# A change to a kernel

A Trainium2 kernel in raw Bass. Each change is traced through the code before it is run; then its result is given, and at the end why.

## The inputs

From the reference program:

~~~python
kernel_name = 'mk_early_fusion_d1_tok_img256_r4_7dc271'
~~~

The reference program's inputs, by name, type and shape:

~~~text
x: float32 [32, 64, 64, 3]
txt: float32 [32, 77, 64]
L0_tok_fc0_w: float32 [3, 64]
L0_tok_fc0_b: float32 [64]
L0_tok_w1r: float32 [4, 64, 64, 16, 16]
L0_tok_w1i: float32 [4, 64, 64, 16, 16]
L0_tok_w2r: float32 [4, 64, 64, 16, 16]
L0_tok_w2i: float32 [4, 64, 64, 16, 16]
L0_tok_pw_w: float32 [4, 64, 64]
L0_tok_pw_b: float32 [4, 64]
L0_tok_gamma: float32 [4, 64]
L0_tok_beta: float32 [4, 64]
L0_tok_fc1_w: float32 [64, 128]
L0_tok_fc1_b: float32 [128]
L0_tok_fc2_w: float32 [128, 1]
L0_tok_fc2_b: float32 [1]
L0_attn_Wqkv: float32 [64, 1536]
L0_attn_bqkv: float32 [1536]
L0_attn_W0: float32 [512, 64]
L0_attn_b0: float32 [64]
L0_ffn_gate_w: float32 [64, 16]
L0_ffn_gate_b: float32 [16]
L0_ffn_w1: float32 [16, 64, 128]
L0_ffn_w2: float32 [16, 64, 128]
L0_ffn_w3: float32 [16, 128, 64]
~~~

## The kernel

This version passes the check below. Parts that the changes do not touch are left out, as marked.

~~~python
import numpy as np
import concourse.bass as bass
from concourse import mybir
from contextlib import ExitStack
IMG, SIDE, CH, WIDTH, LAYERS = 32, 64, 3, 64, 4
M1, M2 = 16, 16
PAIRS = IMG // 2
PX = SIDE * SIDE
KY, KX = 2 * M1, M2
MODES = KY * KX
CHUNKS = 8
CM = MODES // CHUNKS
WP = MODES // 16
HIDDEN1 = 128
TXT, D = 77, 64
SEQ = SIDE + TXT
TOK = IMG * SEQ
EPS = 1e-5
def dft_constants():
# ... lines 20 to 38 left out
    parts = [ident, f1.reshape(128, 64), none, f2.reshape(128, 64), none, i1, avg, i2.reshape(128, 256)]
    return np.concatenate(parts, axis=1).astype(np.float32)
NCONST = 128 + 128 + 128 + 256 + 128 + 256
def build_fno(nc, small, x6, fc0, fc0T, fc0b, wmix, pwT, pwb, gamma, beta, consts, z_d, X_d, G_d, layers=LAYERS):
# ... lines 43 to 45 left out
    with ctx:
        def sb(name, shape, dt=f32):
            return ctx.enter_context(nc.sbuf_tensor(name, shape, dt))
        def sem(name):
            return ctx.enter_context(nc.semaphore(name))
# ... lines 51 to 60 left out
        P = [ctx.enter_context(nc.psum_tensor(f"P{i}", [128, 512], f32)) for i in range(8)]
# ... lines 62 to 85 left out
        rstd, std = small[:, 14:15], small[:, 15:16]
        fc0b4k = small[:, 24:25]
        tmp = small[:, 26:28]
        eps_c, minus = small[:, 28:29], small[:, 29:30]
        S = {n: sem(n) for n in (
# ... lines 91 to 95 left out
            "pe_phase", "act_phase", "dve_phase", "pool_phase", "chain", "pStat", "eStat", "sAggr", "sVar", "sRstd",
            "x0_load", "dbg")}
        zl = [[sem(f"zl{u}{q}") for q in range(4)] for u in range(2)]
        xl = [sem(f"xl{u}") for u in range(4)]
        gl = [sem(f"gl{u}") for u in range(2)]
        xst = [sem(f"xst{u}") for u in range(2)]
        x0st = [sem(f"x0st{u}") for u in range(4)]
        gst = [sem(f"gst{u}") for u in range(2)]
        yst = [sem(f"yst{u}") for u in range(2)]
# ... lines 105 to 109 left out
        def plane_by_kx(X, r, lo, n):
            return X.rearrange("p (k r y x) -> p r x k y", r=3, k=CHUNKS, x=KX)[:, r, lo:lo + n]
# ... lines 112 to 134 left out
        def over_steps(eng, body, last=PAIRS // 2 + 1):
# ... lines 136 to 156 left out
        def _(sp):
# ... lines 158 to 166 left out
            for h in range(2):
                o = slice(h * 64, h * 64 + 64)
# ... lines 169 to 177 left out
            def layer_parameters(l):
                for h in range(2):
                    o = slice(h * 64, h * 64 + 64)
                    sp.dma_start(wbd[o, o], pwT[l]).then_inc(S["s_parload"], 16)
                    for dst, src in ((pwb_c, pwb), (gam_c, gamma), (bet_c, beta)):
                        sp.dma_start(dst[o, :], src[l]).then_inc(S["s_parload"], 16)
# ... lines 184 to 204 left out
            def inv_loads(l, first):
# ... lines 206 to 208 left out
                def step(t, u, q):
                    a = At(t, u, q, 0)
                    inner = not isinstance(a.pair, int)
                    if q == 0 and a.ok:
                        if inner:
                            sp.wait_ge(S["pI1"], l * 64 + a.pair * 4 - 4)
                        for v in range(2):
                            for h in range(2):
                                dst = Gt[u][v * 64:v * 64 + 64, :].rearrange("p (k h o) -> p h k o", h=2, o=WIDTH)[:, h]
                                sp.dma_start(dst, G_s[h, a.t, u, :, :, v]).then_inc(gl[u], 16)
# ... lines 219 to 226 left out
                    o = slice(q * 1024, q * 1024 + 1024)
# ... lines 228 to 235 left out
            def fwd_loads(l):
                enter(sp, "sp", 3 * l)
                def step(t, u, q):
# ... lines 239 to 243 left out
                    o = slice(q * 1024, q * 1024 + 1024)
# ... lines 245 to 261 left out
        def _(pool):
# ... lines 263 to 270 left out
            for b in range(PAIRS):
# ... lines 272 to 275 left out
                nc.gpsimd.tensor_tensor(plane(X, 0), plane(X, 2), minus.rearrange("p (a b) -> p a b", a=1).broadcast_to([128, CHUNKS, CM]), ALU.mult).then_inc(S["a0_neg"], 1)
# ... lines 277 to 279 left out
            def inv(l, rows):
                enter(pool, "pool", 3 * l + 2)
                def step(t, u, q):
                    a = At(t, u, q, 4)
                    if a.ok:
                        pool.wait_ge(S["z_hi"], l * 64 + a.s + 1)
                        nc.gpsimd.tensor_tensor(zparts[0:rows, a.q % 2, 1, :], zbuf[a.par][0:rows, a.q * 1024:a.q * 1024 + 1024],
                                                zparts[0:rows, a.q % 2, 0, :], ALU.subtract).then_inc(S["z_split"], 1)
# ... lines 288 to 296 left out
        def _(pe):
            nc.tensor.nop().then_inc(S["pF2"], 1)
            pe.wait_ge(S["s_const"], 32)
            pe.wait_ge(S["x0_load"], 16)
            def tr(out, in_):
                n = in_.shape[0]
                return nc.tensor.matmul(out, in_, ident[0:n, 0:n], start=True, stop=True, is_transpose=True)
            for kind, g, h in A0:
                if kind == "T1":
                    if g:
                        pe.wait_ge(S["a0_ev"], a0_count("T1", g - 1, h))
                    for i in range(4):
                        o = g * 1024 + h * 512 + i * 128
                        last = tr(P[h][:, i * 128:i * 128 + 96], xall[:, o:o + 128])
# ... lines 311 to 316 left out
                elif kind == "T2":
                    pe.wait_ge(S["a0_ev"], a0_count("F1", 3) if g < 2 else a0_count("T2", g - 2))
                    for i in range(4):
                        last = tr(P[g % 2][:, i * 128:i * 128 + 96], A1[0][0:96, (4 * g + i) * 128:(4 * g + i) * 128 + 128])
# ... lines 321 to 353 left out
            def inv(l, first):
# ... lines 355 to 362 left out
                def step(t, u, q):
                    a = At(t, u, q, 5)
                    if a.ok:
                        wait(pe, "eI1", l * 64 + a.pair * 4 + 4)
                        wait(pe, "eT3", l * 64 + a.s - 1 if not first or not isinstance(a.s, int) else a.s - 1)
                        for i in range(4):
                            j = 4 * a.q + i
                            last = tr(P[2 + a.q % 2][:, i * 128:i * 128 + 128], Ai[a.par][:, j * 128:j * 128 + 128])
# ... lines 371 to 380 left out
                    if a.ok:
                        pe.wait_ge(S["z_split"], l * 64 + a.s + 1)
                        pe.wait_ge(S["eT3"], l * 64 + a.s + 1)
                        for h in range(2):
                            bank = P[4 + 2 * (a.q % 2) + h]
                            wait(pe, "eY", l * 128 + a.s * 2 + h - 3)
                            zh, zlow = (zparts[0:rows, a.q % 2, part, h * 512:h * 512 + 512] for part in range(2))
                            nc.tensor.matmul(bank[:, :], pwh[0:rows, :], zh, start=True, stop=False)
                            nc.tensor.matmul(bank[:, :], pwl[0:rows, :], zh, start=False, stop=False)
                            nc.tensor.matmul(bank[:, :], pwh[0:rows, :], zlow, start=False, stop=False)
                            for i in range(2):
                                half = bank[:, i * 256:i * 256 + 256]
# ... lines 393 to 401 left out
            def fwd(l):
                enter(pe, "pe", 3 * l)
                def step(t, u, q):
                    a = At(t, u, q, 2)
                    if a.ok:
                        wait(pe, "z_gelu", (l - 1) * 64 + a.s + 1)
                        for h in range(2):
                            wait(pe, "eT1", (l - 1) * 128 + a.s * 2 + h - 1)
                            for i in range(4):
                                o = a.q * 1024 + h * 512 + i * 128
                                last = tr(P[h][:, i * 128:i * 128 + 128], zbuf[a.par][:, o:o + 128])
# ... lines 413 to 424 left out
                    if a.ok:
                        wait(pe, "eF1", (l - 1) * 64 + a.pair * 4 + 4)
                        wait(pe, "eT2", (l - 1) * 64 + a.s)
                        for i in range(4):
                            last = tr(P[2][:, i * 128:i * 128 + 128], A1[a.par][:, (4 * a.q + i) * 128:(4 * a.q + i) * 128 + 128])
# ... lines 430 to 447 left out
        def _(act):
            act.wait_ge(S["s_w0"], 36 * 16)
            for b in range(PAIRS):
# ... lines 451 to 453 left out
                nc.scalar.activation(plane(Xs0[b % 4], 1), P[2 * (b % 2)][:, :].rearrange("p (k m) -> p k m", m=CM), ACT.Copy).then_inc(S["a0_re"], 1)
            leave(act, "act")
            def mix(l):
                enter(act, "act", 3 * l + 1)
                for k in range(KY):
# ... lines 459 to 462 left out
                    nc.scalar.activation(Gs[k % 2][0:64, 512:1024], P[n % 4][0:64, :], ACT.Copy).then_inc(S["eMa"], 1)
                leave(act, "act")
            def inv(l, first):
                enter(act, "act", 3 * l + 2)
                def step(t, u, q):
# ... lines 468 to 480 left out
                    if c.ok:
# ... lines 482 to 486 left out
                        nc.scalar.activation(zparts[0:rows, c.q % 2, 0, :], z, ACT.Copy).then_inc(S["z_hi"], 1)
# ... lines 488 to 498 left out
            def fwd(l):
                enter(act, "act", 3 * l)
                def step(t, u, q):
                    a = At(t, u, q, 0)
                    if a.ok:
                        wait(act, zl[a.par][a.q], z_loads_before(l, "A") + a.t * 16 + 16)
                        o = slice(a.q * 1024, a.q * 1024 + 1024)
                        nc.scalar.activation(zbuf[a.par][:, o], zbuf[a.par][:, o], ACT.Gelu, bias=bbi, scale=bsc).then_inc(S["z_gelu"], 1)
                    a = At(t, u, q, 3)
                    if a.ok:
                        act.wait_ge(S["pF1"], (l - 1) * 64 + a.s + 1)
                        nc.scalar.activation(A1[a.par].rearrange("p (k y) -> p y k", y=SIDE)[:, 16 * a.q:16 * a.q + 16],
                                             P[3 + a.q % 2][:, :].rearrange("p (y k) -> p y k", k=2 * KX), ACT.Copy).then_inc(S["eF1"], 1)
                    a = At(t, u, q, 8)
                    if a.ok and a.q % 2 == 1:
# ... lines 514 to 518 left out
                        nc.scalar.activation(plane_by_kx(Xs[a.par], 1, 8 * g, 8), F[:, 0], ACT.Copy)
                        nc.scalar.activation(plane_by_kx(Xs[a.par], 2, 8 * g, 8), F[:, 1], ACT.Copy)
                        nc.scalar.activation(plane_by_kx(Xs[a.par], 0, 8 * g, 8), F[:, 1], ACT.Copy, scale=-1.0).then_inc(S["eF2"], 1)
# ... lines 522 to 533 left out
        def _(dve):
            chained = [0]
            def link(ins):
                chained[0] += 1
                ins.then_inc(S["chain"], 1)
                dve.wait_ge(S["chain"], chained[0])
            dve.wait_ge(S["s_const"], 32)
            link(nc.vector.tensor_copy(i2h[:, :], i2r))
            link(nc.vector.tensor_tensor(i2l[:, :], i2r, i2h[:, :], ALU.subtract))
            nc.vector.nop().then_inc(S["eF2"], 2)
            for n, (kind, g, h) in enumerate(A0):
# ... lines 545 to 547 left out
                if kind == "T1":
                    dst = hT[g % 2][:, h * 512:h * 512 + 512].rearrange("p (i c) -> p i c", c=128)[:, :, 0:96]
                    src = P[h][:, :].rearrange("p (i c) -> p i c", c=128)[:, :, 0:96]
                elif kind == "F1":
                    dst = A1[0][0:96, :].rearrange("p (k y) -> p y k", y=SIDE)[:, 16 * g:16 * g + 16]
                    src = P[3 + g % 2][0:96, :].rearrange("p (y k) -> p y k", k=2 * KX)
                elif kind == "T2":
                    dst = hT2[g % 2][:, 0:512].rearrange("p (i c) -> p i c", c=128)[:, :, 0:96]
                    src = P[g % 2][:, :].rearrange("p (i c) -> p i c", c=128)[:, :, 0:96]
                else:
                    dst = Xx.rearrange("p (r y k) -> p k r y", r=2, k=KX)[:, 4 * g:4 * g + 4]
                    src = P[3 + g % 2][0:96, 0:256].rearrange("p (k r y) -> p k r y", k=4, r=2)
                nc.vector.tensor_copy(dst, src).then_inc(S["a0_ev"], 1)
            dve.wait_ge(S["s_w0"], 36 * 16)
            link(nc.vector.tensor_scalar(fc0b4k, fc0b_c, float(PX), None, ALU.mult))
            for b in range(PAIRS):
# ... lines 564 to 568 left out
                nc.vector.tensor_tensor(Xs0[b % 4][:, CM:CM + 1], Xs0[b % 4][:, CM:CM + 1], fc0b4k, ALU.add).then_inc(S["a0_dc"], 1)
# ... lines 570 to 578 left out
            def inv(l, first):
# ... lines 580 to 586 left out
                if first:
                    nc.vector.tensor_tensor(bias0, P[6][:, 0:1], pwb_c, ALU.add).then_inc(S["eStat"], 1)
# ... lines 589 to 591 left out
                nc.vector.tensor_tensor(pwl[0:rows, :], pw, pwh[0:rows, :], ALU.subtract).then_inc(S["pw_split"], 1)
                def step(t, u, q):
                    a = At(t, u, q, 5)
                    if a.ok:
# ... lines 596 to 600 left out
                        nc.vector.tensor_tensor(atl, P[2 + a.q % 2][:, :], ath, ALU.subtract).then_inc(S["eT3"], 1)
# ... lines 602 to 616 left out
                link(nc.vector.tensor_tensor(e2, mv[:, 0:1], mv[:, 0:1], ALU.mult))
                nc.vector.tensor_tensor(st2[:, 1:2], mv[:, 1:2], e2, ALU.add).then_inc(S["sAggr"], 1)
                dve.wait_ge(S["pStat"], l + 2)
                link(nc.vector.tensor_copy(tmp, P[0][:, 0:2]))
                link(nc.vector.tensor_tensor(e2, tmp[:, 0:1], tmp[:, 0:1], ALU.mult))
                nc.vector.tensor_tensor(e2, tmp[:, 1:2], e2, ALU.subtract).then_inc(S["sVar"], 1)
                dve.wait_ge(S["sRstd"], l + 1)
                link(nc.vector.reciprocal(rstd, std))
                link(nc.vector.tensor_tensor(bsc, rstd, gam_c, ALU.mult))
                link(nc.vector.tensor_tensor(e2, tmp[:, 0:1], bsc, ALU.mult))
                link(nc.vector.tensor_tensor(bbi, bet_c, e2, ALU.subtract))
# ... lines 628 to 652 left out
PER = TOK // ROWS
# ... lines 654 to 656 left out
NT = 376
EXPERTS, HID = 16, 128
def attention_constants():
# ... lines 660 to 662 left out
    order = np.tile(np.arange(EXPERTS, dtype=np.float64), (96, 1))
    ident = np.eye(128)[0:96]
    return np.concatenate([mask, spread, order, ident], axis=1).astype(np.float32)
NACONST = PER + 128 + EXPERTS + 128
# ... lines 667 to 681 left out
        self.par = (u - back) % 2
# ... lines 683 to 686 left out
def build_head(nc, bsc, bbi, z_d, H_d, txt, fc1, fc1b, fc2, fc2b):
# ... lines 688 to 690 left out
    with ctx:
        sb = lambda name, shape, dt=f32: ctx.enter_context(nc.sbuf_tensor(name, shape, dt))
        sem = lambda name: ctx.enter_context(nc.semaphore(name))
# ... lines 694 to 696 left out
        ghi, glo = sb("hgh", [128, 2, 4, 512], f32r), sb("hgl", [128, 2, 4, 512], f32r)
# ... lines 698 to 702 left out
        one = sb("h1", [128, 1])
        ob, ob2 = sb("hob", [32, 512]), sb("hob2", [32, 512])
        P = [ctx.enter_context(nc.psum_tensor(f"HP{i}", [128, 512], f32)) for i in range(8)]
        zeroed, params, text, parts, chain = sem("h_zeroed"), sem("h_params"), sem("h_text"), sem("h_parts"), sem("h_chain")
        z_in = [[sem(f"h_z{u}{q}") for q in range(4)] for u in range(2)]
        h_ready, z_hi, z_split, hid_done, g_ready, g_hi, g_split, out_done, ob_ready, stored = (
            sem("h_" + n) for n in ("ready", "zhi", "zsplit", "hid_done", "g_ready", "ghi", "gsplit", "out_done", "ob_ready", "stored"))
        half_sum = sem("h_half")
# ... lines 711 to 741 left out
        def _(pool):
            nc.gpsimd.memset(f1[:, :, :], 0.0)
            nc.gpsimd.memset(one[:, :], 1.0)
            nc.gpsimd.memset(fz[:, :], 0.0).then_inc(zeroed, 1)
            pool.wait_ge(zeroed, 1)
            def step(t, u, q):
                a = At(t, u, q, 0)
                if a.ok:
# ... lines 750 to 752 left out
                    nc.gpsimd.tensor_tensor(zhi[:, a.q % 2, :], z, one[:, :].broadcast_to([128, 1024]), ALU.mult).then_inc(z_hi, 1)
                    pool.wait_ge(z_hi, a.s + 1)
                    nc.gpsimd.tensor_tensor(zlo[:, a.q % 2, :], z, zhi[:, a.q % 2, :], ALU.subtract).then_inc(z_split, 1)
# ... lines 756 to 773 left out
        def _(pe):
            pe.wait_ge(parts, 1)
            def step(t, u, q):
                a = At(t, u, q, 1)
                if a.ok:
                    pe.wait_ge(z_split, a.s + 1)
                    for k in range(4):
                        h, o = k // 2, (k % 2) * 512
                        hi, lo = zhi[:, a.q % 2, o:o + 512], zlo[:, a.q % 2, o:o + 512]
                        wait(pe, g_ready, a.s * 4 + k - 3)
                        nc.tensor.matmul(P[k][:, :], f1hi[:, h, :], hi, start=True, stop=False)
                        nc.tensor.matmul(P[k][:, :], f1lo[:, h, :], hi, start=False, stop=False)
                        nc.tensor.matmul(P[k][:, :], f1hi[:, h, :], lo, start=False, stop=True).then_inc(hid_done, 1)
                a = At(t, u, q, 3)
                if a.ok:
                    if a.par == 0 and a.q == 0:
                        wait(pe, ob_ready, a.t)
                    for k in range(4):
                        j = (k // 2) * 16 + a.par * 8 + a.q * 2 + k % 2
                        pe.wait_ge(g_split, a.s * 4 + k + 1)
                        nc.tensor.matmul(P[4][0:64, :], fzr[:, 63 - j:127 - j], ghi[:, a.q % 2, k, :],
# ... lines 795 to 800 left out
        def _(dve):
            chained = [0]
            def link(ins):
                chained[0] += 1
                ins.then_inc(chain, 1)
                dve.wait_ge(chain, chained[0])
            dve.wait_ge(params, 80)
            link(nc.vector.tensor_copy(f1hi[:, :, :], f1[:, :, :]))
            link(nc.vector.tensor_tensor(f1lo[:, :, :], f1[:, :, :], f1hi[:, :, :], ALU.subtract))
            link(nc.vector.tensor_copy(fzr[:, :], fz[:, :]))
            nc.vector.tensor_tensor(fzr[:, 95:96], fz[:, 63:64], fzr[:, 63:64], ALU.subtract).then_inc(parts, 1)
            def step(t, u, q):
                a = At(t, u, q, 1)
                if a.ok:
                    for k in range(4):
# ... lines 816 to 818 left out
                        nc.vector.tensor_copy(ghi[:, a.q % 2, k, :], g[:, a.q % 2, k, :]).then_inc(g_hi, 1)
                        dve.wait_ge(g_hi, a.s * 4 + k + 1)
                        nc.vector.tensor_tensor(glo[:, a.q % 2, k, :], g[:, a.q % 2, k, :], ghi[:, a.q % 2, k, :], ALU.subtract).then_inc(g_split, 1)
                a = At(t, u, q, 3)
                if a.ok and a.par == 1 and a.q == 3:
                    dve.wait_ge(out_done, a.t * 8 + 8)
                    wait(dve, stored, a.t * 64)
                    nc.vector.tensor_scalar(ob2[:, :], P[4][32:64, :], bia[0:32, 1:2], None, ALU.add).then_inc(half_sum, 1)
                    dve.wait_ge(half_sum, a.t + 1)
                    nc.vector.tensor_tensor(ob[:, :], P[4][0:32, :], ob2[:, :], ALU.add).then_inc(ob_ready, 1)
            over_pairs_steps(dve, step)
def layernorm(nc, ALU, AX, link, dve, act_sqrt, H, xn, stat, n=PER):
    mean, var, rstd = stat[:, 0:n], stat[:, n:2 * n], stat[:, 2 * n:3 * n]
    Hv = H.rearrange("p (j d) -> p j d", d=D)
    first, second = xn[:, :, 0:D], xn[:, :, D:2 * D]
    def over_d(x):
        return x.rearrange("p (j o) -> p j o", o=1).broadcast_to([ROWS, n, D])
    link(nc.vector.tensor_reduce(mean, Hv, axis=AX.X, op=ALU.add))
    link(nc.vector.tensor_scalar(mean, mean, 1.0 / D, None, ALU.mult))
    link(nc.vector.tensor_tensor(first, Hv, over_d(mean), ALU.subtract))
    link(nc.vector.tensor_tensor(second, first, first, ALU.mult))
    link(nc.vector.tensor_reduce(var, second, axis=AX.X, op=ALU.add))
    act_sqrt(var, rstd)
    link(nc.vector.reciprocal(rstd, rstd))
    link(nc.vector.tensor_tensor(first, first, over_d(rstd), ALU.mult))
    return nc.vector.tensor_copy(second, first)
def build_attention(nc, H, H_d, wqkv, bqkv, w0, b0, aconst):
# ... lines 846 to 848 left out
    with ctx:
        sb = lambda name, shape, dt=f32: ctx.enter_context(nc.sbuf_tensor(name, shape, dt))
        sem = lambda name: ctx.enter_context(nc.semaphore(name))
        cst = sb("ac", [96, NACONST])
        mask, spread, ident = cst[:, 0:PER], cst[:, PER:PER + 128], cst[:, PER + 128 + EXPERTS:]
        xT = sb("axT", [128, TOK], f32r)
        whi, wlo = sb("awh", [128, 12, 128], f32r), sb("awl", [128, 12, 128], f32r)
        bias = sb("ab", [128, 24])
        VT = sb("aV", [128, HP, TOK])
        QT = sb("aQ", [128, TOK])
        KZ = sb("aKZ", [128, ROWS, 2, 48])
        KZv = KZ[:, :, :, :].rearrange("p (b s) h c -> p b s h c", s=3)
        w0s, b0s = sb("aw0", [128, HP, D]), sb("ab0", [D, 1])
# ... lines 862 to 864 left out
        wraw = QT[:, 0:12 * 128].rearrange("p (c m) -> p c m", c=12)
        xn = VT[0:96, 0:2, :].rearrange("p a n -> p (a n)")[:, 0:PER * 128].rearrange("p (j d) -> p j d", d=128)
        Dg = sb("aD", [96, ROWS, PER])
        oT = QT[0:D, :]
        TILES = [(b, min(b + 9, ROWS)) for b in range(0, ROWS, 9)]
        NTI = len(TILES)
        P = [ctx.enter_context(nc.psum_tensor(f"AP{i}", [128, 512], f32)) for i in range(8)]
        S = {n: sem("at_" + n) for n in ("h", "par", "chain", "var", "rstd", "xn", "tr", "xT", "zero", "qkv", "evA", "evD", "kz", "sc", "max", "exp", "diag", "norm", "sp", "av", "o", "oA", "ot", "done", "whi", "wready")}
# ... lines 873 to 882 left out
        def dests(hp, x, s, r):
            if x == 0:
                yield slice(0, 128), QT[:, :].rearrange("p (r s) -> p s r", s=3)[:, s, r * NT:r * NT + NT]
            elif x == 1:
                for h in range(2):
                    o = slice(h * 64, h * 64 + 64)
                    yield o, KZv[o, r * 8:r * 8 + 8, s, h, 0:PER]
            else:
                yield slice(0, 128), VT[:, hp, :].rearrange("p (b s i) -> p b s i", s=3, i=PER)[:, r * 8:r * 8 + 8, s]
        def tiled(tile, x):
            return tile if x == 0 else tile.rearrange("p (b i) -> p b i", i=PER)
        @block.sync
        def _(sp):
            sp.dma_start(H, H_d.rearrange("i n -> (i n)").rearrange("(p n) -> p n", p=ROWS)).then_inc(S["h"], 16)
            sp.dma_start(cst[:, :], aconst).then_inc(S["par"], 16)
            for h in range(2):
                sp.dma_start(wraw[h * 64:h * 64 + 64], wqkv).then_inc(S["par"], 16)
            sp.dma_start(bias[:, 0:12], bqkv).then_inc(S["par"], 16)
            sp.dma_start(w0s[:, :, :], w0).then_inc(S["par"], 16)
# ... lines 902 to 907 stand in the diff
                    pool.wait_ge(S["sp"], hp * NTI)
                for b in range(IMG):
                    pool.wait_ge(S["exp"], hp * ROWS + b * 3 + 3)
                    own = E[:, b % 2, :].rearrange("p (k n) -> p k n", k=3)[:, :, 0:3 * PER - 2:3]
                    nc.gpsimd.tensor_tensor(Dg[:, b * 3:b * 3 + 3, :], own, mask.rearrange("p (o c) -> p o c", o=1).broadcast_to([96, 3, PER]), ALU.mult).then_inc(S["diag"], 1)
        @block.tensor
        def _(pe):
            pe.wait_ge(S["par"], 96)
            pe.wait_ge(S["xn"], 1)
            for j in range(PER):
                if j >= 8 and j % 4 == 0:
                    pe.wait_ge(S["xT"], j // 4 - 1)
                last = nc.tensor.matmul(P[(j // 4) % 2][:, (j % 4) * 96:(j % 4) * 96 + 96], xn[:, j, :], ident[:, 0:96], start=True, stop=True, is_transpose=True)
# ... lines 921 to 927 stand in the diff
                    if n >= 6:
                        pe.wait_ge(S["evA" if n % 2 == 0 else "evD"], n // 2 - 2)
                    rows = xT[:, x * THIRD + r * NT:x * THIRD + r * NT + NT]
                    nc.tensor.matmul(P[n % 6][:, 0:NT], whi[:, s * HP + hp, :], rows, start=True, stop=False)
                    nc.tensor.matmul(P[n % 6][:, 0:NT], wlo[:, s * HP + hp, :], rows, start=False, stop=True).then_inc(S["qkv"], 1)
                    n += 1
                pe.wait_ge(S["evA"], hp * 18 + 18)
                pe.wait_ge(S["evD"], hp * 18 + 18)
                for b in range(IMG + 6):
                    m = hp * IMG + b
                    if b < IMG:
                        if m >= 4:
                            pe.wait_ge(S["exp"], (m - 4) * 3 + 3)
# ... lines 941 to 944 left out
                    if i is not None:
                        (lo, hi), m = TILES[i], hp * NTI + i
# ... lines 947 to 949 left out
                        nc.tensor.matmul(P[6 + m % 2][:, 0:(hi - lo) * PER], spread, Dg[:, lo:hi, :].rearrange("p b c -> p (b c)"), start=True, stop=True).then_inc(S["sp"], 1)
            for i, (lo, hi) in enumerate(TILES):
# ... lines 952 to 954 left out
                for hp in range(HP):
                    last = nc.tensor.matmul(P[i % 2][0:D, 0:(hi - lo) * PER], w0s[:, hp, :], VT[:, hp, lo * PER:hi * PER], start=hp == 0, stop=hp == HP - 1)
                last.then_inc(S["o"], 1)
            pe.wait_ge(S["oA"], NTI)
            for g in range(6):
                if g >= 2:
                    pe.wait_ge(S["done"], g - 1)
                js = range(g * 8, min(g * 8 + 8, PER))
                for j in js:
                    last = nc.tensor.matmul(P[2 + g % 2][0:96, (j - g * 8) * D:(j - g * 8) * D + D], oT[:, j:j + 1 + PER * 95:PER], ident[0:D, 0:D], start=True, stop=True, is_transpose=True)
                last.then_inc(S["ot"], 1)
        @block.scalar
# ... lines 967 to 973 stand in the diff
                    if n % 2 == 0:
                        act.wait_ge(S["qkv"], n + 1)
                        if n % 36 == 0:
                            act.wait_ge(S["zero"], 1)
                            if hp:
                                act.wait_ge(S["sc"], hp * IMG)
                        c = s * HP + hp + (12 if x == 0 else 0)
                        for rows, dst in dests(hp, x, s, r):
                            last = nc.scalar.activation(dst, tiled(P[n % 6][rows, 0:NT], x), ACT.Identity, bias=bias[rows, c:c + 1], scale=0.125 if x == 0 else 1.0)
                        last.then_inc(S["evA"], 1)
                    n += 1
                for b in range(IMG):
# ... lines 986 to 992 left out
            for i, (lo, hi) in enumerate(TILES):
                act.wait_ge(S["o"], i + 1)
                dst = oT.rearrange("d (b i s) -> d b s i", i=PER, s=3)[:, lo // 3:hi // 3]
                nc.scalar.activation(dst, P[i % 2][0:D, 0:(hi - lo) * PER].rearrange("d (b s i) -> d b s i", s=3, i=PER), ACT.Identity, bias=b0s[:, :]).then_inc(S["oA"], 1)
        @block.vector
        def _(dve):
            chained = [0]
            def link(ins):
                chained[0] += 1
                ins.then_inc(S["chain"], 1)
                dve.wait_ge(S["chain"], chained[0])
            dve.wait_ge(S["h"], 16)
            link(nc.vector.memset(stat[:, 3 * PER:], EPS))
            def act_sqrt(var, rstd):
                link(nc.vector.tensor_copy(var, var)) if False else None
                nc.vector.nop().then_inc(S["var"], 1)
# ... lines 1009 to 1018 stand in the diff
                dve.wait_ge(S["tr"], g + 1)
                k = min(4, PER - 4 * g)
                src = P[g % 2][:, 0:k * 96].rearrange("d (j p) -> d j p", p=96)
                link(nc.vector.tensor_copy(xv[:, 4 * g:4 * g + k], src))
                nc.vector.tensor_tensor(xv[64:128, 4 * g:4 * g + k], src[64:128], xv[64:128, 4 * g:4 * g + k], ALU.subtract).then_inc(S["xT"], 1)
            n = 0
            for hp in range(HP):
                for x, s, r in groups(hp):
                    if n % 2 == 1:
                        dve.wait_ge(S["qkv"], n + 1)
                        if n % 36 == 1:
                            dve.wait_ge(S["zero"], 1)
# ... lines 1031 to 1033 left out
                        for rows, dst in dests(hp, x, s, r):
                            last = nc.vector.tensor_scalar(dst, tiled(P[n % 6][rows, 0:NT], x), bias[rows, c:c + 1], 0.125 if x == 0 else 1.0, ALU.add, ALU.mult)
                        last.then_inc(S["evD"], 1)
                    n += 1
                for b in range(IMG + 6):
# ... lines 1039 to 1043 left out
                    if i is not None:
                        lo, hi = TILES[i]
                        dve.wait_ge(S["exp"], hp * ROWS + hi)
                        link(nc.vector.reciprocal(sums[:, lo:hi], sums[:, lo:hi]))
                        dve.wait_ge(S["diag"], hp * IMG + hi // 3)
                        dd = Dg[:, lo:hi, :]
                        nc.vector.tensor_tensor(dd, dd, sums[:, lo:hi].rearrange("p (b o) -> p b o", o=1).broadcast_to([96, hi - lo, PER]), ALU.mult).then_inc(S["norm"], 1)
                    i = tile_at(b, 7)
                    if i is not None:
                        (lo, hi), m = TILES[i], hp * NTI + i
                        dve.wait_ge(S["evA"], (hp + 1) * 18)
                        dve.wait_ge(S["sp"], m + 1)
                        v = VT[:, hp, lo * PER:hi * PER]
                        nc.vector.tensor_tensor(v, P[6 + m % 2][:, 0:(hi - lo) * PER], v, ALU.mult).then_inc(S["av"], 1)
            for g in range(6):
                dve.wait_ge(S["ot"], g + 1)
                k = min(8, PER - g * 8)
                h = H[:, g * 512:g * 512 + k * D]
                nc.vector.tensor_tensor(h, P[2 + g % 2][0:96, 0:k * D], h, ALU.add).then_inc(S["done"], 1)
def build_moe(nc, H, out, dT_d, gate, gateb, w12, w3, aconst):
    f32, f32r = mybir.dt.float32, mybir.dt.float32r
    ALU, ACT, AX = mybir.AluOpType, mybir.ActivationFunctionType, mybir.AxisListType
    ctx = ExitStack()
    with ctx:
        sb = lambda name, shape, dt=f32: ctx.enter_context(nc.sbuf_tensor(name, shape, dt))
        sem = lambda name: ctx.enter_context(nc.semaphore(name))
        cst = sb("mc", [96, NACONST])
        order, ident = cst[:, PER + 128:PER + 128 + EXPERTS], cst[:, PER + 128 + EXPERTS:]
        xT = sb("mxT", [128, TOK], f32r)
# ... lines 1073 to 1078 stand in the diff
        dTs = sb("mdT", [EXPERTS, TOK])
# ... lines 1080 to 1098 stand in the diff
            for h in range(2):
                sp.dma_start(wraw[h * 64:h * 64 + 64], w12).then_inc(S["par"], 16)
                sp.dma_start(graw[h * 64:h * 64 + 64, :], gate).then_inc(S["par"], 16)
            sp.dma_start(w3s[:, :, :], w3).then_inc(S["par"], 16)
            sp.dma_start(gb[:, :], gateb.broadcast_to([96, EXPERTS])).then_inc(S["par"], 16)
            sp.wait_ge(S["dte"], 12)
            sp.dma_start(dT_d, dTs[:, :]).then_inc(S["dst"], 16)
            sp.wait_ge(S["dst"], 16)
            for n in range(12 * 4):
                t, c = n // 4, n % 4
                if n >= 2:
                    sp.wait_ge(S["hid"], (n - 2) * QE + QE)
                src = dT_d[c * QE:c * QE + QE, t * NT:t * NT + NT].rearrange("(o e) n -> o e n", o=1).broadcast_to([128, QE, NT])
                sp.dma_start(dB[:, n % 2], src).then_inc(dbs[n % 2], 16)
            for g in range(6):
                sp.wait_ge(S["fin"], g + 1)
                k = min(8, PER - g * 8)
                sp.dma_start(out.rearrange("i n -> (i n)").rearrange("(p n) -> p n", p=ROWS)[:, g * 512:g * 512 + k * D], H[:, g * 512:g * 512 + k * D]).then_inc(S["st"], 16)
# ... lines 1117 to 1128 stand in the diff
            pe.wait_ge(S["xn"], 1)
            for j in range(PER):
                if j >= 8 and j % 4 == 0:
                    pe.wait_ge(S["xT"], j // 4 - 1)
                last = nc.tensor.matmul(P[(j // 4) % 2][:, (j % 4) * 96:(j % 4) * 96 + 96], xn[:, j, :], ident[:, 0:96], start=True, stop=True, is_transpose=True)
                if j % 4 == 3 or j == PER - 1:
                    last.then_inc(S["tr"], 1)
            pe.wait_ge(S["xT"], 12)
            pe.wait_ge(S["w"], 1)
            for j in range(PER):
                last = nc.tensor.matmul(P[2 + j // 16][0:96, (j % 16) * 32:(j % 16) * 32 + 32], xT[:, j:j + 1 + PER * 95:PER], ghi[:, :], start=True, stop=True)
            last.then_inc(S["lg"], 1)
            pe.wait_ge(S["rt"], 1)
            for g in range(12):
                if g >= 2:
                    pe.wait_ge(S["dte"], g - 1)
                k = min(4, PER - 4 * g)
# ... lines 1146 to 1169 stand in the diff
                    pe.wait_ge(S["fin"], g - 1)
                for j in range(g * 8, min(g * 8 + 8, PER)):
                    last = nc.tensor.matmul(P[6 + g % 2][0:96, (j - g * 8) * D:(j - g * 8) * D + D], acc[:, j:j + 1 + PER * 95:PER], ident[0:D, 0:D], start=True, stop=True, is_transpose=True)
# ... lines 1173 to 1196 stand in the diff
            def link(ins):
                chained[0] += 1
                ins.then_inc(S["chain"], 1)
                dve.wait_ge(S["chain"], chained[0])
            link(nc.vector.memset(stat[:, 3 * PER:], EPS))
            def act_sqrt(var, rstd):
# ... lines 1203 to 1214 stand in the diff
                k = min(4, PER - 4 * g)
                src = P[g % 2][:, 0:k * 96].rearrange("d (j p) -> d j p", p=96)
# ... lines 1217 to 1224 stand in the diff
            def over_j(x):
                return x.rearrange("p (o e) -> p o e", o=1).broadcast_to([ROWS, PER, E_])
            dve.wait_ge(S["lg"], 1)
            for b in range(3):
                k = min(16, PER - 16 * b)
                src = P[2 + b][0:96, 0:k * 32].rearrange("p (j w e) -> p j w e", w=2, e=E_)
                link(nc.vector.tensor_copy(lg[:, 16 * b:16 * b + k], src[:, :, 1]))
                link(nc.vector.tensor_tensor(lg[:, 16 * b:16 * b + k], src[:, :, 0], lg[:, 16 * b:16 * b + k], ALU.add))
            link(nc.vector.tensor_tensor(lg, lg, over_j(gb[:, :]), ALU.add))
            link(nc.vector.tensor_reduce(cols[0], lg, axis=AX.X, op=ALU.max))
            nc.vector.tensor_tensor(lg, lg, over_e(cols[0]), ALU.subtract).then_inc(S["lgd"], 1)
            dve.wait_ge(S["lgd"], 2)
            link(nc.vector.tensor_reduce(cols[0], lg, axis=AX.X, op=ALU.add))
            link(nc.vector.reciprocal(cols[0], cols[0]))
            link(nc.vector.tensor_tensor(pr, lg, over_e(cols[0]), ALU.mult))
            link(nc.vector.tensor_copy(rest, pr))
# ... lines 1241 to 1252 stand in the diff
            link(nc.vector.tensor_tensor(pr, pr, one1, ALU.mult))
            nc.vector.tensor_tensor(disp[:, :, :], pr, over_e(cols[1]), ALU.mult).then_inc(S["rt"], 1)
            dv = dTs[:, :].rearrange("e (p j) -> e j p", j=PER)
            for g in range(12):
# ... lines 1257 to 1268 stand in the diff
                h = H[:, g * 512:g * 512 + k * D]
                nc.vector.tensor_tensor(h, P[6 + g % 2][0:96, 0:k * D], h, ALU.add).then_inc(S["fin"], 1)
def build(nc, a, out):
    f32 = mybir.dt.float32
    z_d = nc.dram_tensor("z_d", (PAIRS, 128, PX), f32).ap()
    X_d = nc.dram_tensor("X_d", (CHUNKS, WIDTH, IMG, 3 * CM), f32).ap()
    G_d = nc.dram_tensor("G_d", (IMG, 2, KY, KX * WIDTH), f32).ap()
    H_d = nc.dram_tensor("H_d", (IMG, SEQ * D), f32).ap()
    dT_d = nc.dram_tensor("dT_d", (EXPERTS, TOK), f32).ap()
    with ExitStack() as ctx:
        small = ctx.enter_context(nc.sbuf_tensor("small", [128, 64], f32))
        build_fno(nc, small, a["x6"], a["fc0"], a["fc0T"], a["fc0b"], a["wmix"], a["pwT"], a["pwb"], a["gamma"], a["beta"], a["consts"], z_d, X_d, G_d)
        build_head(nc, small[:, 12:13], small[:, 13:14], z_d, H_d, a["txt"], a["fc1"], a["fc1b"], a["fc2"], a["fc2b"])
        H = ctx.enter_context(nc.sbuf_tensor("H", [ROWS, PER * D], f32))
        build_attention(nc, H[:, :], H_d, a["wqkv"], a["bqkv"], a["w0"], a["b0"], a["aconst"])
        build_moe(nc, H[:, :], out, dT_d, a["gate"], a["gateb"], a["w12"], a["w3"], a["aconst"])
def kernel(**inputs):
# ... lines 1286 to 1294 left out
    wqkv = f["attn_Wqkv"].reshape(D, 3, D, HEADS).transpose(0, 1, 3, 2)
    bqkv = f["attn_bqkv"].reshape(3, D, HEADS).transpose(2, 1, 0).reshape(HP, 128, 3).transpose(1, 2, 0)
    host = {
        "x6": d["x"].reshape(2, PAIRS, PX, CH).transpose(1, 0, 3, 2).reshape(PAIRS, 2 * CH, PX),
        "txt": d["txt"].reshape(IMG, TXT * D),
# ... lines 1300 to 1306 left out
        "wqkv": wqkv.reshape(D, 12, 128), "bqkv": bqkv.reshape(128, 12),
        "w0": f["attn_W0"].reshape(D, HEADS, D).transpose(1, 0, 2).reshape(HP, 128, D).transpose(1, 0, 2),
        "b0": f["attn_b0"].reshape(D, 1),
        "gate": f["ffn_gate_w"], "gateb": f["ffn_gate_b"].reshape(1, EXPERTS),
# ... lines 1311 to 1320 left out
    out = nc.dram_tensor("out_0", (IMG, SEQ * D), _mybir.dt.float32, kind="ExternalOutput").ap()
    build(nc, aps, out)
    r = _run(nc, [arrays], core_ids=[0])
    return r.results[0]["out_0"].reshape(IMG, SEQ, D)
~~~

## The check

Each version is built for the chip and then run in the instruction-level simulator with its race detector on. The run must end, and the outputs must be finite and agree with the reference within bounds. A version can fail by a data race, a semaphore race, a deadlock, NaN or inf, wrong values, a read of memory that it has not written, or a refusal by the build. The simulator fills memory that was never written with NaN and refuses most reads of bytes that still belong to an earlier tile. The race detector takes semaphore waits and drains, with what follows from them, as order. Queue order serves between TensorE's matmuls and transposes, except in the row-tile case below; on another engine it does not order a compute instruction's write after an earlier compute instruction's read, whatever the distance. It also counts as data races, when nothing orders them, two engines on one PSUM bank and 32-partition quadrant, reads included; two matmuls from different row tiles of one tiling mode into one bank and quadrant; and two Pool instructions in which different Q7 cores both read or both write the same 16 partitions, the cores being counted from each operand's start partition. A wait on an engine's compute instruction covers its earlier compute instructions. Most reads of SBUF or PSUM bytes last written under another tensor's name are refused, padding included.

## Change 1, to the kernel above

~~~diff
--- before.py
+++ after.py
@@ -902,6 +902,10 @@
             sp.dma_start(b0s[:, :], b0).then_inc(S["par"], 16)
         @block.gpsimd
         def _(pool):
+            pool.wait_ge(S["par"], 96)
+            nc.gpsimd.tensor_copy(whi[:, :, :], wraw).then_inc(S["whi"], 1)
+            pool.wait_ge(S["whi"], 1)
+            nc.gpsimd.tensor_tensor(wlo[:, :, :], wraw, whi[:, :, :], ALU.subtract).then_inc(S["wready"], 1)
             nc.gpsimd.memset(KZ[:, :, :, :], 0.0).then_inc(S["zero"], 1)
             for hp in range(HP):
                 if hp:
@@ -921,7 +925,7 @@
                 if j % 4 == 3 or j == PER - 1:
                     last.then_inc(S["tr"], 1)
             pe.wait_ge(S["xT"], 12)
-            pe.wait_ge(S["wready"], 1)
+            pe.wait_ge(S["wready"], 2)
             n = 0
             for hp in range(HP):
                 for x, s, r in groups(hp):
@@ -967,7 +971,7 @@
         def _(act):
             act.wait_ge(S["var"], 1)
             nc.scalar.activation(stat[:, 2 * PER:3 * PER], stat[:, PER:2 * PER], ACT.Sqrt, bias=stat[:, 3 * PER:3 * PER + 1], scale=1.0 / D).then_inc(S["rstd"], 1)
-            act.wait_ge(S["wready"], 1)
+            act.wait_ge(S["wready"], 2)
             n = 0
             for hp in range(HP):
                 for x, s, r in groups(hp):
@@ -1009,10 +1013,7 @@
                 dve.wait_ge(S["rstd"], 1)
             layernorm(nc, ALU, AX, link, dve, act_sqrt, H, xn, stat).then_inc(S["xn"], 1)
             dve.wait_ge(S["par"], 96)
-            link(nc.vector.tensor_copy(whi[:, :, :], wraw))
             link(nc.vector.tensor_scalar(bias[:, 12:24], bias[:, 0:12], 0.125, None, ALU.mult))
-            link(nc.vector.tensor_tensor(wlo[:, :, :], wraw, whi[:, :, :], ALU.subtract))
-            dve.wait_ge(S["chain"], chained[0])
             nc.vector.nop().then_inc(S["wready"], 1)
             xv = xT[:, :].rearrange("d (p j) -> d j p", j=PER)
             for g in range(12):
@@ -1073,6 +1074,7 @@
         whi, wlo = sb("mwh", [128, EXPERTS, 2 * HID], f32r), sb("mwl", [128, EXPERTS, 2 * HID], f32r)
         ghi = sb("mg", [128, 2 * EXPERTS], f32r)
         w3s = sb("mw3", [128, EXPERTS, D])
+        w3r = sb("mw3r", [128, EXPERTS, 2, D], f32r)
         scr = sb("mscr", [128, 8 * PER * EXPERTS])
         xn = sb("mxn", [96, PER, 128])
         disp = sb("mdisp", [96, PER, EXPERTS])
@@ -1080,19 +1082,23 @@
         oT = dTs
         acc = sb("macc", [D, TOK])
         dB = sb("mdB", [128, 2, EXPERTS // 4, NT])
-        s1 = sb("ms1", [128, 2, NT])
-        hid = sb("mhid", [128, 3, NT])
+        s1 = sb("ms1", [128, 3, NT])
+        hid = sb("mhid", [128, 6, NT])
+        hhi, hlo = sb("mhh", [128, 4, NT], f32r), sb("mhl", [128, 4, NT], f32r)
+        acc2 = sb("macc2", [D, NT])
         stat = sb("mst", [96, 3 * PER + 1])
         small = sb("msm", [96, 4 * PER])
         gb = sb("mgb", [96, EXPERTS])
         wraw = scr[:, 0:EXPERTS * 2 * HID].rearrange("p (e m) -> p e m", e=EXPERTS)
         graw = scr[:, EXPERTS * 2 * HID:EXPERTS * 2 * HID + EXPERTS]
         P = [ctx.enter_context(nc.psum_tensor(f"MP{i}", [128, 512], f32)) for i in range(8)]
-        S = {n: sem("m_" + n) for n in ("par", "chain", "var", "rstd", "xn", "tr", "xT", "w", "lg", "lgd", "rt", "dt", "dte", "dst", "h", "silu", "prod", "hid", "acc", "accd", "ot", "fin", "st")}
+        S = {n: sem("m_" + n) for n in ("par", "chain", "var", "rstd", "xn", "tr", "xT", "w", "wh", "lg", "lgd", "rt", "dt", "dte", "dst", "h", "silu", "prod", "hid", "acc", "accd", "acch", "hi", "lo", "ot", "fin", "st")}
         dbs = [sem(f"m_db{u}") for u in range(2)]
         block = ctx.enter_context(nc.Block())
         STEPS = 12 * EXPERTS
         QE = EXPERTS // 4
+        H_BANKS = ((0, 1, 6), (2, 3, 7))
+        HI, LO, W3 = 4, 5, 7
         @block.sync
         def _(sp):
             sp.dma_start(cst[:, :], aconst).then_inc(S["par"], 16)
@@ -1117,12 +1123,18 @@
             sp.wait_ge(S["st"], 96)
         @block.gpsimd
         def _(pool):
+            pool.wait_ge(S["par"], 112)
+            parts = ((graw, ghi[:, 0:EXPERTS], ghi[:, EXPERTS:]), (wraw, whi[:, :, :], wlo[:, :, :]), (w3s[:, :, :], w3r[:, :, 0], w3r[:, :, 1]))
+            for i, (raw, hi, lo) in enumerate(parts):
+                nc.gpsimd.tensor_copy(hi, raw).then_inc(S["wh"], 1)
+                pool.wait_ge(S["wh"], i + 1)
+                nc.gpsimd.tensor_tensor(lo, raw, hi, ALU.subtract).then_inc(S["w"], 1)
             for n in range(STEPS):
                 q = n // QE
                 pool.wait_ge(S["prod"], n + 1)
                 if n % QE == 0:
                     pool.wait_ge(dbs[q % 2], (q // 2 + 1) * 16)
-                nc.gpsimd.tensor_tensor(hid[:, n % 3, :], hid[:, n % 3, :], dB[:, q % 2, n % QE, :], ALU.mult).then_inc(S["hid"], 1)
+                nc.gpsimd.tensor_tensor(hid[:, n % 6, :], hid[:, n % 6, :], dB[:, q % 2, n % QE, :], ALU.mult).then_inc(S["hid"], 1)
         @block.tensor
         def _(pe):
             pe.wait_ge(S["par"], 112)
@@ -1146,24 +1158,26 @@
                 for i in range(k):
                     last = nc.tensor.matmul(P[5 + g % 2][0:EXPERTS, i * 96:i * 96 + 96], disp[:, 4 * g + i, :], ident[:, 0:96], start=True, stop=True, is_transpose=True)
                 last.then_inc(S["dt"], 1)
-            for n in range(STEPS + 3):
+            pe.wait_ge(S["w"], 3)
+            for n in range(STEPS + W3):
                 if n < STEPS:
                     t, e = n // EXPERTS, n % EXPERTS
                     x = xT[:, t * NT:t * NT + NT]
-                    if n >= 2:
-                        pe.wait_ge(S["prod"], n - 1)
+                    if n >= 3:
+                        pe.wait_ge(S["prod"], n - 2)
                     for k in range(2):
-                        o = slice(k * HID, k * HID + HID)
-                        nc.tensor.matmul(P[2 * k + n % 2][:, 0:NT], whi[:, e, o], x, start=True, stop=False)
-                        nc.tensor.matmul(P[2 * k + n % 2][:, 0:NT], wlo[:, e, o], x, start=False, stop=True).then_inc(S["h"], 1)
-                m = n - 3
+                        o, bank = slice(k * HID, k * HID + HID), P[H_BANKS[k][n % 3]]
+                        nc.tensor.matmul(bank[:, 0:NT], whi[:, e, o], x, start=True, stop=False)
+                        nc.tensor.matmul(bank[:, 0:NT], wlo[:, e, o], x, start=False, stop=True).then_inc(S["h"], 1)
+                m = n - W3
                 if m >= 0:
                     t, e = m // EXPERTS, m % EXPERTS
-                    pe.wait_ge(S["hid"], m + 1)
+                    pe.wait_ge(S["lo"], m + 1)
                     if e == 0 and t >= 2:
                         pe.wait_ge(S["accd"], t - 1)
-                    last = nc.tensor.matmul(P[4 + t % 2][0:D, 0:NT], w3s[:, e, :], hid[:, m % 3, :], start=e == 0, stop=e == EXPERTS - 1)
-                    last.then_inc(S["acc"], 1)
+                    w = w3r[:, e, :, :].rearrange("p w d -> p (w d)")
+                    nc.tensor.matmul(P[4 + t % 2][:, 0:NT], w, hhi[:, m % 4, :], start=e == 0, stop=False)
+                    nc.tensor.matmul(P[4 + t % 2][:, 0:NT], w, hlo[:, m % 4, :], start=False, stop=e == EXPERTS - 1).then_inc(S["acc"], 1)
             pe.wait_ge(S["accd"], 12)
             for g in range(6):
                 if g >= 2:
@@ -1173,24 +1187,32 @@
                 last.then_inc(S["ot"], 1)
         @block.scalar
         def _(act):
+            def half_sum(t):
+                act.wait_ge(S["acc"], (t + 1) * EXPERTS)
+                if t:
+                    act.wait_ge(S["accd"], t)
+                nc.scalar.activation(acc2[:, :], P[4 + t % 2][D:2 * D, 0:NT], ACT.Copy).then_inc(S["acch"], 1)
             act.wait_ge(S["var"], 1)
             nc.scalar.activation(stat[:, 2 * PER:3 * PER], stat[:, PER:2 * PER], ACT.Sqrt, bias=stat[:, 3 * PER:3 * PER + 1], scale=1.0 / D).then_inc(S["rstd"], 1)
             act.wait_ge(S["lgd"], 1)
             lg = scr[0:96, 0:PER * EXPERTS]
             nc.scalar.activation(lg, lg, ACT.Exp).then_inc(S["lgd"], 1)
-            for n in range(STEPS):
+            for n in range(STEPS + LO):
+                if n < STEPS:
+                    act.wait_ge(S["h"], 2 * n + 1)
+                    if n >= 3:
+                        act.wait_ge(S["prod"], n - 2)
+                    nc.scalar.activation(s1[:, n % 3, :], P[H_BANKS[0][n % 3]][:, 0:NT], ACT.Silu).then_inc(S["silu"], 1)
+                m = n - HI
+                if 0 <= m < STEPS:
+                    act.wait_ge(S["hid"], m + 1)
+                    if m >= 4:
+                        act.wait_ge(S["acc"], m - 3)
+                    nc.scalar.activation(hhi[:, m % 4, :], hid[:, m % 6, :], ACT.Copy).then_inc(S["hi"], 1)
                 t, e = n // EXPERTS, n % EXPERTS
-                act.wait_ge(S["h"], 2 * n + 1)
-                if n >= 2:
-                    act.wait_ge(S["prod"], n - 1)
-                nc.scalar.activation(s1[:, n % 2, :], P[n % 2][:, 0:NT], ACT.Silu).then_inc(S["silu"], 1)
-                if e == 2 and t >= 1:
-                    pass
-                if e == 6 and t >= 1:
-                    act.wait_ge(S["acc"], t * EXPERTS)
-                    nc.scalar.activation(acc[:, (t - 1) * NT:t * NT], P[4 + (t - 1) % 2][0:D, 0:NT], ACT.Copy).then_inc(S["accd"], 1)
-            act.wait_ge(S["acc"], 12 * EXPERTS)
-            nc.scalar.activation(acc[:, 11 * NT:12 * NT], P[5][0:D, 0:NT], ACT.Copy).then_inc(S["accd"], 1)
+                if e == 7 and t >= 1:
+                    half_sum(t - 1)
+            half_sum(11)
         @block.vector
         def _(dve):
             chained = [0]
@@ -1203,12 +1225,6 @@
                 nc.vector.nop().then_inc(S["var"], 1)
                 dve.wait_ge(S["rstd"], 1)
             layernorm(nc, ALU, AX, link, dve, act_sqrt, H, xn[:, :, :], stat).then_inc(S["xn"], 1)
-            dve.wait_ge(S["par"], 112)
-            link(nc.vector.tensor_copy(whi[:, :, :], wraw))
-            link(nc.vector.tensor_tensor(wlo[:, :, :], wraw, whi[:, :, :], ALU.subtract))
-            link(nc.vector.tensor_copy(ghi[:, 0:EXPERTS], graw))
-            link(nc.vector.tensor_tensor(ghi[:, EXPERTS:], graw, ghi[:, 0:EXPERTS], ALU.subtract))
-            nc.vector.nop().then_inc(S["w"], 1)
             xv = xT[:, :].rearrange("d (p j) -> d j p", j=PER)
             for g in range(12):
                 dve.wait_ge(S["tr"], g + 1)
@@ -1217,8 +1233,8 @@
                 link(nc.vector.tensor_copy(xv[:, 4 * g:4 * g + k], src))
                 nc.vector.tensor_tensor(xv[64:128, 4 * g:4 * g + k], src[64:128], xv[64:128, 4 * g:4 * g + k], ALU.subtract).then_inc(S["xT"], 1)
             n, E_ = PER * EXPERTS, EXPERTS
-            arr = [scr[0:96, i * n:i * n + n].rearrange("p (j e) -> p j e", e=E_) for i in range(8)]
-            lg, pr, hit, idx, one1, one2, rest, tmp = arr
+            arr = [scr[0:96, i * n:i * n + n].rearrange("p (j e) -> p j e", e=E_) for i in range(7)]
+            lg, pr, hit, idx, one1, one2, rest = arr
             cols = [small[:, i * PER:i * PER + PER] for i in range(4)]
             def over_e(x):
                 return x.rearrange("p (j o) -> p j o", o=1).broadcast_to([ROWS, PER, E_])
@@ -1241,12 +1257,11 @@
             for top, one in ((cols[1], one1), (cols[2], one2)):
                 link(nc.vector.tensor_reduce(top, rest, axis=AX.X, op=ALU.max))
                 link(nc.vector.tensor_tensor(hit, rest, over_e(top), ALU.is_equal))
-                link(nc.vector.tensor_scalar(idx, hit, -float(E_), float(E_), ALU.mult, ALU.add))
-                link(nc.vector.tensor_tensor(idx, idx, over_j(order), ALU.add))
+                link(nc.vector.scalar_tensor_tensor(idx, hit, -float(E_), over_j(order), ALU.mult, ALU.add))
                 link(nc.vector.tensor_reduce(cols[3], idx, axis=AX.X, op=ALU.min))
                 link(nc.vector.tensor_tensor(one, idx, over_e(cols[3]), ALU.is_equal))
-                link(nc.vector.tensor_scalar(tmp, one, -2.0, None, ALU.mult))
-                link(nc.vector.tensor_tensor(rest, rest, tmp, ALU.add))
+                if one is one1:
+                    link(nc.vector.scalar_tensor_tensor(rest, one, -2.0, rest, ALU.mult, ALU.add))
             link(nc.vector.tensor_tensor(cols[1], cols[1], cols[2], ALU.add))
             link(nc.vector.reciprocal(cols[1], cols[1]))
             link(nc.vector.tensor_tensor(one1, one1, one2, ALU.add))
@@ -1257,12 +1272,22 @@
                 dve.wait_ge(S["dt"], g + 1)
                 k = min(4, PER - 4 * g)
                 nc.vector.tensor_copy(dv[:, 4 * g:4 * g + k], P[5 + g % 2][0:EXPERTS, 0:k * 96].rearrange("e (j p) -> e j p", p=96)).then_inc(S["dte"], 1)
-            for m in range(STEPS):
-                dve.wait_ge(S["h"], 2 * m + 2)
-                dve.wait_ge(S["silu"], m + 1)
-                if m >= 3:
-                    dve.wait_ge(S["acc"], m - 2)
-                nc.vector.tensor_tensor(hid[:, m % 3, :], P[2 + m % 2][:, 0:NT], s1[:, m % 2, :], ALU.mult).then_inc(S["prod"], 1)
+            def whole_sum(t):
+                dve.wait_ge(S["acch"], t + 1)
+                nc.vector.tensor_tensor(acc[:, t * NT:(t + 1) * NT], P[4 + t % 2][0:D, 0:NT], acc2[:, :], ALU.add).then_inc(S["accd"], 1)
+            for n in range(STEPS + LO):
+                if n < STEPS:
+                    dve.wait_ge(S["h"], 2 * n + 2)
+                    dve.wait_ge(S["silu"], n + 1)
+                    nc.vector.tensor_tensor(hid[:, n % 6, :], P[H_BANKS[1][n % 3]][:, 0:NT], s1[:, n % 3, :], ALU.mult).then_inc(S["prod"], 1)
+                m = n - LO
+                if m >= 0:
+                    dve.wait_ge(S["hi"], m + 1)
+                    nc.vector.tensor_tensor(hlo[:, m % 4, :], hid[:, m % 6, :], hhi[:, m % 4, :], ALU.subtract).then_inc(S["lo"], 1)
+                t, e = n // EXPERTS, n % EXPERTS
+                if e == 9 and t >= 1:
+                    whole_sum(t - 1)
+            whole_sum(11)
             for g in range(6):
                 dve.wait_ge(S["ot"], g + 1)
                 k = min(8, PER - g * 8)
~~~

### Trace

1. The hunks in order.
 - Attention: the `whi`/`wlo` split moves from DVE to Pool. `wready` goes from 1 to 2, and PE and ACT wait for 2.
 - MoE buffers: new `w3r`, `hhi`, `hlo` and `acc2`; `s1` has 3 slots and `hid` 6.
 - MoE semaphores and banks: new `wh`, `acch`, `hi`, `lo`; `H_BANKS = ((0, 1, 6), (2, 3, 7))`.
 - MoE Pool: it splits the gate, `w12` and `w3` weights, incrementing `w` once per part (3 in all), and uses `hid[n % 6]`.
 - MoE PE: `w >= 3` before the main loop, three-deep h banks, and a second product through `w3r` with M = 128.
 - MoE ACT: `half_sum`, the `hhi` copy at lag 4, and Silu on three banks.
 - MoE DVE: weight split removed, `tmp` dropped, `scalar_tensor_tensor` in the routing, `hlo` at lag 5, and `whole_sum`.

2. Attention split. Pool waits `par` 96, copies `wraw` to `whi`, waits `whi` 1 and subtracts into `wlo`, which increments `wready`. Is a wait for 2 ambiguous? The only increments are that one and the DVE nop, so 2 needs both. `wraw` aliases `QT[:, 0:1536]`. ACT writes `QT` only after `wready` 2. DVE writes `QT` only after `qkv`, which PE issues after `wready` 2. The bias scaling sits in a `link`, so its chain wait precedes the nop. Every Pool operand here starts at partition 0 and spans 128 partitions, so each core stays on its own 16. This part is ordered.

3. MoE weight split on Pool. `par` 112 is seven DMAs of 16: `cst`, two `wraw`, two `graw`, `w3s`, `gb`. The tuple begins with `graw`, so `w` = 1 means only the `ghi` halves are done, 2 means `whi`/`wlo`, and 3 means `w3r`. PE's logits still wait `pe.wait_ge(S["w"], 1)`, enough for `ghi`. The main loop waits 3, enough for the rest.

4. What else hung on `w` 1? `wraw = scr[:, 0:4096]`, and `lg` is `arr[0]`, that is `scr[0:96, 0:752]` (PER = 47, 47·16 = 752). DVE used to read `wraw` itself, linked, before writing `lg`. Now Pool reads `wraw` in part i = 1.
 - DVE's first write is `link(nc.vector.tensor_copy(lg[:, 16 * b:16 * b + k], src[:, :, 1]))` after `dve.wait_ge(S["lg"], 1)`.
 - `lg` was incremented by PE, which had waited `w >= 1` and `xT` 12.
 - Neither wait reaches Pool's i = 1 copy or subtraction. The printed DVE lines before it wait `rstd`, `tr`, chain and `lg`, none carrying `w` 2.

 So Pool's read of `wraw` and DVE's write of the same bytes (96 partitions, 752 columns) are unordered. In time the layernorm may well finish after the split, but no wait says so. This is a data race.

5. Bank 6 at the start of the main loop. The dispatch transposes use `P[5 + g % 2]`, so g = 11 lands in bank 6 and DVE reads it: `nc.vector.tensor_copy(dv[...], P[5 + g % 2][0:EXPERTS, ...])`. PE's last wait in that loop is at g = 11: `dte >= 10`, covering g = 9. Then comes `pe.wait_ge(S["w"], 3)`, which concerns Pool only.
 - n = 0: banks 0 and 2, no wait. m = -7, no second product.
 - n = 1: banks 1 and 3, no wait.
 - n = 2: banks `P[6]` and `P[7]`. `if n >= 3` is false, so there is no wait.

 PE therefore writes bank 6, all quadrants, with nothing ordering it after DVE's g = 11 read of partitions 0–15. The earlier kernel's first h trips used only banks 0–3. The Trainium skill's PSUM page says the chip does not arbitrate a TensorE write against a VectorE read in one bank and quadrant; it raises `PSUM_COLLISION`, and reads can return wrong data. Only the four matmuls of n = 0 and 1 separate the two, so real overlap is plausible too. This is a second race.

6. The six `hid` slots. DVE at step n writes `hid[n % 6]`; at step n - 1 its `hlo` read took m = n - 6, the same slot. For n = 6, step 5 reads `hid[0]` and step 6 writes `hid[0]`. The waits between are `h` 14 and `silu` 7. PE's h of n = 6 waited `prod` 4, and its preceding trips have m < 0, so no `lo`. ACT's Silu 6 waited `prod` 4; by then its own `hi` trips reach m = 1, which wait `hid` 2. None depends on `lo` 1. On DVE, queue order does not order a write after an earlier read under the stated check, so this pair is also unordered. Pool's and ACT's uses of that slot are covered by `hi` 1.

7. Remaining ring slots. `s1` and the h banks: ACT and PE at n wait `prod` n - 2, which covers slot n - 3. `hhi[m % 4]`: ACT waits `acc` m - 3, covering PE's product m - 4 and, through `lo`, DVE's read. `hlo` inherits that through `hi`.

8. Deadlock? Take t = 1. ACT at n = 23 wants `acc` 16, PE's m = 15 at its n = 22. That needs `lo` 16, from DVE at n = 20, which needs `hi` 16, from ACT at n = 19. PE at n = 22 needs `prod` 20. All lie earlier, so it moves. `whole_sum(0)` at DVE n = 25 wants `acch` 1 from ACT n = 23. PE's `accd` 1 for t = 2 is wanted at n = 39, after DVE n = 25. PE's last trip, n = 198, takes m = 191, and `half_sum(11)` and `whole_sum(11)` follow it.

9. The second product. `w` is 128 columns, hi and lo halves, so rows 0–63 and 64–127 of bank 4 or 5 hold the two sums. `half_sum` reads partitions 64–127 on ACT; DVE reads 0–63 after `acch`, and one PSUM tensor input is legal. `acc2` reuse is closed by `accd` t. The values look right.

10. Routing. `one2` never updates `rest`, which is not used for a third pick. With `idx` = order - 16·hit, the minimum still selects the first hit, so the added constant was not needed. `tmp` has no remaining reader.

11. Weighing. Three unordered pairs stand: Pool's `wraw` reads against DVE's `lg` writes, PE's n = 2 write to bank 6 against DVE's last dispatch copy, and the `hid` reuse on DVE. The first is met earliest, and the missing order holds on every schedule. The forecast is a data race report.

Verdict before the run: it fails with a data race (chance of passing: 4 in 100).

### Result

The version failed with a data race.

~~~text
RaceCondition: Single-core race (core 0)
WRITE(mscr) without proper synchronization with prior op READ(mscr) which is Pool instruction #549, but this WRITE is only synchronized with Pool instructions through #547.
Prior Instruction I-20118 :  PL TensorTensor wait:S[m_wh]>=2 out=[dt.float32r@mwl_set:[[4096, 128], [1, 4096]]] in=[dt.float32@mscr_set:[[6016, 128], [1, 4096]], dt.float32r@mwh_set:[[4096, 128], [1, 4096]]] op=AluOpType.subtract  update:S[m_w]++1
Current Instruction I-23574 : DVE TensorCopy wait:S[m_lg]>=1 out=[dt.float32@mscr_set:[[6016, 96], [1, 256]]] in=[dt.float32@MP2_set+16:[[512, 96], [32, 16], [1, 16]]]  update:S[m_chain]++1
~~~

## Trying a fix

Step 4 found it: Pool #549, the subtract waiting `m_wh` 2, reads `wraw` in `mscr`, while DVE's 256-column copy after `m_lg` 1 is ordered only through #547. DVE needs `w` 2. The races of steps 5 and 6 are mended with `dte` 12 and `lo` n - 5.

~~~diff
--- before.py
+++ after.py
@@ -1160,4 +1160,5 @@
                 last.then_inc(S["dt"], 1)
             pe.wait_ge(S["w"], 3)
+            pe.wait_ge(S["dte"], 12)
             for n in range(STEPS + W3):
                 if n < STEPS:
@@ -1242,4 +1243,5 @@
                 return x.rearrange("p (o e) -> p o e", o=1).broadcast_to([ROWS, PER, E_])
             dve.wait_ge(S["lg"], 1)
+            dve.wait_ge(S["w"], 2)
             for b in range(3):
                 k = min(16, PER - 16 * b)
@@ -1280,4 +1282,6 @@
                     dve.wait_ge(S["h"], 2 * n + 2)
                     dve.wait_ge(S["silu"], n + 1)
+                    if n >= 6:
+                        dve.wait_ge(S["lo"], n - 5)
                     nc.vector.tensor_tensor(hid[:, n % 6, :], P[H_BANKS[1][n % 3]][:, 0:NT], s1[:, n % 3, :], ALU.mult).then_inc(S["prod"], 1)
                 m = n - LO
~~~

`w` 2 covers both reads of `wraw`, `dte` 12 covers the last read of bank 6, and `lo` n - 5 covers the `hlo` read of slot n - 6, made at step n - 1. Each awaited increment is issued earlier and needs nothing behind the new wait, so no deadlock is added. Pool's third `w` increment follows the two counted. What remains is a hidden fault in the new second product or the left-out lines; a pass is likely. Chance of passing: 86 in 100.

The patched version passed the check.

The run confirms that the three added waits together pass the check; the patched version was not run on a chip. The run of change 1 reported only the `mscr` pair, so the waits on `dte` 12 and `lo` n - 5 are argued from the code, and no run tested one alone. The patch cures the fault and keeps the moved split. Each product from n = 6 now waits for the `hlo` subtraction of the step before.

## Why change 1 failed

Rule, from the message and the check: a compute instruction's write must be ordered after every earlier read of the same bytes, by semaphore waits or drains and what follows from them. Between compute instructions queue order serves only for TensorE's matmuls and transposes, except for two from different row tiles of one tiling mode into one bank and quadrant, so the rule holds for a compute instruction's read on the writer's own engine too, as in step 6.

In the kernel before the change DVE split the weights itself. The removed `link(nc.vector.tensor_tensor(wlo[:, :, :], wraw, ...))` waited on `chain` before DVE reached `lg`. Moving the split to Pool dropped that order.

On a chip the engines run in parallel and only semaphores order them, as the Trainium skill's architecture page states. A late Pool would read routing values as weights. Whether Pool would be late is not run, so harm depends on timing.

The trace in hindsight. The cause was right, and step 4 decided it.

Step 5 is false in one count: "Only the four matmuls of n = 0 and 1". Each trip issues two matmuls for each of two `k`, so eight. Its finding about bank 6 stands in the code.

The second and third faults (bank 6, step 5; `hid` reuse, step 6) were not reported, so the runs do not settle them. The patched version has neither: `pe.wait_ge(S["dte"], 12)` covers the last dispatch copy, and `dve.wait_ge(S["lo"], n - 5)` covers the `hlo` read of m = n - 6. Step 4's remark that layernorm may finish after the split is a guess.

To carry over. When work that reads a scratch buffer moves to another engine, find the next write into those bytes and check that its waits reach the moved reads. Where one semaphore counts several parts, check which part each wait value proves.
